# A change to a kernel

A Trainium2 kernel in Tile. Each change is traced through the code before it is run; then its result is given, and at the end why.

## The kernel

This version passes the check below. Parts that the changes do not touch are left out, as marked.

~~~python
import itertools
from contextlib import ExitStack
import concourse.bass as bass
import concourse.tile as tile
from concourse import mybir
from concourse.masks import make_identity
from concourse._compat import with_exitstack
F32 = mybir.dt.float32
BF16 = mybir.dt.bfloat16
FP8 = mybir.dt.float8e4
I32 = mybir.dt.int32
U8 = mybir.dt.uint8
# ... lines 13 to 15 left out
PSUM = bass.MemoryType.PSUM
P = 128
# ... lines 18 to 22 left out
def kernel_body(
# ... lines 24 to 38 left out
    e_bhh: bass.AP,
    n_wih: bass.AP,
    n_whh: bass.AP,
    n_bih: bass.AP,
    n_bhh: bass.AP,
    neigh_w: bass.AP,
    lin_w: bass.AP,
    out: bass.AP,
):
    nc = tc.nc
    N, F = x.shape
    NT = -(-N // P)
    FC = F // P
    HD = a1.shape[0] // 2
    H = F // HD
    K = gat_w.shape[0]
    GT = 4
    CB = 4
    W = GT * P
    CT = 32
# ... lines 59 to 70 stand in the diff
        return tc.tile_pool(name=name, bufs=bufs, reuse_waits="tile", **kw)
    const = ctx.enter_context(tc.tile_pool(name="const", bufs=1))
    xpool = ctx.enter_context(tc.tile_pool(name="xpool", bufs=1))
    small = ctx.enter_context(tc.tile_pool(name="small", bufs=4))
    dram = ctx.enter_context(tc.tile_pool(name="dram", bufs=1, space=bass.MemoryType.DRAM))
    ident = const.tile([P, P], F32, name="ident")
    make_identity(nc, ident)
    offdiag = const.tile([P, P], F32, name="offdiag")
    nc.vector.tensor_scalar(offdiag, ident, -1.0, 1.0, ALU.mult, ALU.add)
    offdiag_h = const.tile([P, P], BF16, name="offdiag_h")
    nc.vector.tensor_copy(offdiag_h, offdiag)
    neg_half = const.tile([P, 1], F32, name="neg_half")
    nc.gpsimd.memset(neg_half, -0.5)
# ... lines 84 to 98 stand in the diff
    st = xpool.tile([P, NT, 2, K], F32, name="st")
    e_col = xpool.tile([P, NT, K], F32, name="e_col")
    def moments(src, n):
        bst = small.tile([P, 6], F32, tag="bn_st", name="bn_st")
        nc.vector.bn_stats(bst[:n], src[:n])
        mv = small.tile([P, 2], F32, tag="bn_mv", name="bn_mv", bufs=12)
        nc.vector.bn_aggr(mv[:n], bst[:n])
        rstd = small.tile([P, 1], F32, tag="bn_rs", name="bn_rs", bufs=12)
        nc.vector.tensor_scalar(rstd[:n], mv[:n, 1:2], EPS, None, ALU.add)
        nc.gpsimd.tensor_tensor(rstd[:n], rstd[:n], neg_half[:n], ALU.pow)
        return mv[:n, 0:1], rstd[:n]
    def layernorm(dst, src, n):
        mean, rs = moments(src, n)
        nc.vector.tensor_scalar(dst[:n], src[:n], mean, rs, ALU.subtract, ALU.mult)
    def transposed(ps, pool, src, n, tag):
        pt = ps.tile([P, 4, P], F32, tag="tr", name="tr")
        for f in range(FC):
            nc.tensor.transpose(pt[:, f, :n], src[:n, f * P : (f + 1) * P], ident[:n, :n])
        dst = pool.tile([P, FC, P], F32, tag=tag, name=tag)
        nc.scalar.copy(dst[:, :, :n], pt[:, :FC, :n])
        return dst
    def rows_of_columns(ps, dst, col, n):
        m = dst.shape[1]
        pt = ps.tile([P, 4, P], F32, tag="tr", name="tr")
# ... lines 123 to 132 left out
    def load_block(pool, lo, hi, b, bufs):
        c0, c1 = blocks[b]
        s = pool if bufs is None else pool.tile([P, CB, W], F32, tag="blk", name="blk", bufs=bufs)
        for t in range(lo, hi):
            n, at = sz(t), (t - lo) * P
            nc.sync.dma_start(s[:, : c1 - c0, at : at + n], adj_t[t, :, c0:c1, :n])
            if c0 <= t < c1:
                d = s[:, t - c0, at : at + n]
                nc.gpsimd.tensor_tensor(d, d, offdiag[:, :n], ALU.mult)
        return s
# ... lines 143 to 145 left out
    def weights(pool, name, w, queue=nc.sync):
        wt = pool.tile([P, w.shape[0] // P, w.shape[1]], F32, name=name)
        queue.dma_start(wt, w.rearrange("(c p) j -> p c j", p=P))
        return wt
    def layer2_end(ps, pool, lwn, t, y):
        n = sz(t)
        xt = transposed(ps, pool, y, n, "xt")
        pz = ps.tile([P, 2 * F], F32, tag="pz", name="pz")
        for f in range(FC):
            nc.tensor.matmul(pz[:n], xt[:, f, :n], lwn[:, f, :], start=(f == 0), stop=(f == FC - 1))
        nc.scalar.copy(h3[t][:n], pz[:n, F:])
        nc.vector.tensor_tensor(y[:n], y[:n], pz[:n, :F], ALU.add)
        nc.gpsimd.dma_start(y3_d[t], y[:n])
    def gru_columns(pool, b, bih, bhh):
        raw = pool.tile([P, 2, 3 * FC], F32, tag="braw", name="braw", bufs=2)
        for i, src in enumerate((bih, bhh)):
            nc.scalar.dma_start(raw[:, i], src.rearrange("(c p) -> p c", p=P))
        nc.vector.tensor_tensor(raw[:, 0, : 2 * FC], raw[:, 0, : 2 * FC], raw[:, 1, : 2 * FC], ALU.add)
        nc.vector.tensor_scalar(
            b[:, 0:2].rearrange("p a c -> p (a c)"), raw[:, 0, : 2 * FC], 0.5, None, ALU.mult
# ... lines 166 to 180 stand in the diff
        w = width(lo, hi)
        acc = [ps_s.tile([P, W], F32, tag="s", name="s") for f in range(FC)]
        for bi, (c0, c1) in enumerate(blocks):
            s = load_block(*((eblk, lo, hi, bi, 4) if loads % 5 else (early, lo, hi, bi, None)))
            loads += 1
            for c2 in range(c0, c1, 2):
                for f in range(FC):
                    for c in range(c2, min(c2 + 2, c1)):
                        nc.tensor.matmul(
                            acc[f][:, :w], xs[c][:, f * P : (f + 1) * P], s[:, c - c0, :w],
                            start=(c == 0), stop=(c == NT - 1),
                        )
                yield c2
        supt = eblk.tile([P, FC, W], F32, tag="supt", name="supt", bufs=2)
        for f in range(FC):
            nc.scalar.copy(supt[:, f, :w], acc[f][:, :w])
        edges.append((g, supt))
    uw = const.tile([P, FC, K], F32, name="uw")
    lwn_d = dram.tile([P, FC, 2 * F], F32, name="lwn_d")
    def load_lwn(pool):
        lwn = pool.tile([P, FC, 2 * F], F32, name="lwn", bufs=1)
        nc.sync.dma_start(lwn, lwn_d)
        return lwn
    b_edge, b_node = (const.tile([P, 4, FC], F32, name=f"bcol{i}") for i in range(2))
    negative = const.tile([P, NT], F32, name="negative")
    nc.gpsimd.memset(negative, 0.0)
    TILES = P // CT
# ... lines 208 to 220 left out
    if True:
# ... lines 222 to 230 left out
        if True:
            def load_fall(dst, g, queue):
                at, w = spans[g][0] * P, width(*spans[g])
                off = at - spans[g - g % 2][0] * P
                queue.dma_start(dst[:, :, off : off + w], bcast_rows(fall_d, at, w))
            def layer1_projection(pool, t):
                n = sz(t)
                xt = transposed(ps_t, pool, xs[t], n, "xt")
# ... lines 239 to 251 left out
                pf = ps_t.tile([P, 4, P], F32, tag="tr", name="pf")
# ... lines 253 to 261 left out
            with pool("l0", 2) as l0:
# ... lines 263 to 280 left out
                with pool("prep", side="right") as prep:
                    a1_b = prep.tile([P, 2 * HD], F32, name="a1_b")
                    nc.scalar.dma_start(a1_b, bcast(a1, 2 * HD))
                    for f in range(FC):
                        for s in range(2):
                            tmp = prep.tile([P, H, HD], F32, tag="t1", name="t1")
# ... lines 287 to 292 left out
                            at = s * (H + F)
                            nc.vector.tensor_reduce(w1_a[:, f, at : at + H], tmp, AX.X, ALU.add)
                    for k in range(K):
                        wk = weights(prep, f"wk{k}", gat_w[k], nc.scalar)
# ... lines 297 to 305 left out
                    accs = [ps_acc.tile([P, 512], F32, tag="acc", name="acc") for _ in range(ahead)]
# ... lines 307 to 324 left out
                    acc = ps_acc.tile([P, 512], F32, tag="acc", name="acc")
# ... lines 326 to 333 left out
                    for o in range(FC):
                        pt = ps_t.tile([P, 4, P], F32, tag="tr", name="pt")
# ... lines 336 to 338 left out
                    for i in range(FC):
                        pt = ps_m.tile([P, 2 * F], F32, tag="pm", name="pt")
# ... lines 341 to 354 left out
                for t in range(ahead + 1, NT):
                    s = load_strip(l0, t)
                    last, acc = acc, ps_acc.tile([P, 512], F32, tag="acc", name="acc")
# ... lines 358 to 364 left out
            if True:
                banks = [range(g, min(g + TILES, len(spans))) for g in range(0, len(spans), TILES)]
# ... lines 367 to 373 left out
                def edge_part(t, m):
                    for b, w, acc in zip(banks, bw, pu):
                        for j, g in enumerate(b):
                            at = spans[g][0] * P
# ... lines 378 to 381 left out
                def edge_logits(pool, rows):
                    evs = rows.tile([P, len(banks), W], F32, tag="supt", name="evs", bufs=2)
                    for b, w, acc in zip(banks, bw, pu):
                        full = len(b) * CT
                        parts = pool.tile([P, W], F32, tag="parts", name="parts")
                        nc.scalar.copy(parts[:full, :w], acc[:full, :w])
                        pe = ps_t.tile([P, 4, P], F32, tag="tr", name="pe").rearrange("p i q -> p (i q)")
                        nc.tensor.matmul(
                            pe[: K * TILES, :w], add_parts[:full].rearrange("p k j -> p (k j)"), parts[:full, :w],
                            start=True, stop=True,
                        )
                        ev = evs[: K * TILES, b.start // TILES]
                        nc.scalar.copy(ev[:, :w], pe[: K * TILES, :w])
                        nc.vector.scalar_tensor_tensor(ev[:, :w], ev[:, :w], ALPHA, ev[:, :w], ALU.mult, ALU.max)
                        pc = ps_t.tile([P, 4, P], F32, tag="tr", name="pc")
                        for i in range(w // P):
                            nc.tensor.transpose(
                                pc[:, i, : K * TILES], ev[:, i * P : (i + 1) * P], ident[: K * TILES, : K * TILES]
# ... lines 400 to 406 stand in the diff
                            )
                def layer1_end(pool, t, s, sums, dens):
                    n = sz(t)
                    at = (t - [lo for lo, hi in spans if hi > t][0]) * P
                    pt = ps_t.tile([P, 4, P], F32, tag="tr", name="tr")
                    for q in range(H // 2):
                        nc.tensor.transpose(pt[:n, q, :], sums[q][s][:, at : at + n], ident)
                    nc.tensor.transpose(pt[:n, H // 2, :], dens[s][:, at : at + n], ident)
                    nc.gpsimd.tensor_tensor(xs[t][:n], xs[t][:n], beta_b[:n], ALU.add)
                    yield
                    rden = small.tile([P, H // 2, 2], F32, tag="rdenh", name="rdenh")
                    totals = pt[:n, H // 2, :].rearrange("p (q i c) -> p q i c", i=2, c=CT)[:, :, :, CT - 1]
                    if s == 0:
                        nc.vector.reciprocal(rden[:n], totals)
                    else:
                        for q in range(H // 2):
                            nc.vector.reciprocal(rden[:n, q], totals[:, q ^ s])
                    o = pool.tile([P, F], F32, tag="o", name="o", bufs=len(ended))
                    nc.vector.tensor_tensor(
                        o[:n].rearrange("p (h d) -> p h d", d=HD),
                        pt[:n, : H // 2, :].rearrange("p q (i d) -> p (q i) d", d=HD),
                        rden[:n].rearrange("p q i -> p (q i)")[:, :, None].to_broadcast([n, H, HD]),
                        ALU.mult,
                    )
                    mean, rs = moments(o, n)
                    nc.vector.scalar_tensor_tensor(o[:n], o[:n], mean, gamma_b[:n], ALU.subtract, ALU.mult)
                    yield
                    nc.vector.scalar_tensor_tensor(o[:n], o[:n], rs, xs[t][:n], ALU.mult, ALU.add)
                    mean, rs = moments(o, n)
                    yield
                    nc.vector.tensor_scalar(xs[t][:n], o[:n], mean, rs, ALU.subtract, ALU.mult)
                def mask_row(m, t):
                    nc.scalar.copy(m[:, :N], mask[:, t, :])
# ... lines 440 to 448 stand in the diff
                    nc.vector.tensor_tensor(own, own, offdiag_h[:n, :n], ALU.mult)
                    pm = ps_t.tile([P, 4, P], F32, tag="tr", name="pm")
                    for f in range(FC):
                        nc.tensor.matmul(
                            pm[:n, 0, :K], xt[:, f, :n], uw[:, f, :], start=(f == 0), stop=(f == FC - 1)
                        )
                    u = small.tile([P, K], F32, tag="u", name="u")
                    nc.scalar.copy(u[:n], pm[:n, 0, :K])
                    left = u[:n]
                    for i in range(3):
                        part = u_parts[:n, t, i * K : (i + 1) * K]
                        split.tensor_copy(part, left)
                        if i < 2:
                            r = small.tile([P, K], F32, tag="u_left", name="u_left")
                            split.tensor_tensor(r[:n], left, part, ALU.subtract)
                            left = r[:n]
                    for _ in range(gap):
                        yield
# ... lines 467 to 480 left out
                for g in range(0, len(spans), 2):
                    segs = spans[g : g + 2]
                    at, w = segs[0][0] * P, width(segs[0][0], segs[-1][1])
                    if g >= 4:
                        falls.append(fallp.tile([P, H, 2 * W], F32, tag="fall_b", name="fall_b"))
# ... lines 486 to 490 left out
                    def step(c):
# ... lines 492 to 498 left out
                        if q == 1 and c % 2 == 0 and c // 2 < len(halves):
                            t = ended[c // 2][0]
                            rows = two_rows[t % 2]
# ... lines 502 to 507 left out
                    for q in range(H // 2):
                        acc = [ps_acc.tile([P, W], F32, tag="acc", name="acc") for _ in segs]
                        den = ps_acc.tile([P, W], F32, tag="acc", name="den")
# ... lines 511 to 539 left out
                        got = []
# ... lines 541 to 549 left out
                def more(n):
# ... lines 551 to 568 left out
                ends = [layer1_end(tail, *a) for a in ended]
# ... lines 570 to 581 left out
            pt = ps_t.tile([P, 4, P], F32, tag="tr", name="pl")
# ... lines 583 to 587 left out
    def gru_t(ps, pool, dst, xt_in, ht, w, wih, whh, b):
        for j in range(FC):
            got = {}
            for i, nm in enumerate(("r", "z", "h", "n")):
                lo = min(i, 2) * F + j * P
                terms = []
                if nm != "n":
                    terms += [(whh[:, f, lo : lo + P], ht[:, f, :w]) for f in range(FC)]
                if nm != "h":
                    terms += [(wih[:, f, lo : lo + P], xt_in[:, f, :w]) for f in range(FC)]
                g = ps.tile([P, W], F32, tag="gate", name="gate")
                for q, (lt, rt) in enumerate(terms):
                    nc.tensor.matmul(g[:, :w], lt, rt, start=(q == 0), stop=(q == len(terms) - 1))
                if nm == "n":
                    got[nm] = g
                else:
                    s = pool.tile([P, W], F32, tag=f"g_{nm}", name=f"g_{nm}")
                    nc.scalar.activation(
                        s[:, :w], g[:, :w], AF.Identity if nm == "h" else AF.Tanh,
                        scale=0.5, bias=b[:, i, j : j + 1],
                    )
                    got[nm] = s
            r, z, h, n = got["r"][:, :w], got["z"][:, :w], got["h"][:, :w], got["n"][:, :w]
            nc.vector.scalar_tensor_tensor(r, r, 1.0, h, ALU.add, ALU.mult)
            nc.vector.tensor_tensor(r, r, n, ALU.add)
            nc.scalar.activation(r, r, AF.Tanh, bias=b[:, 3, j : j + 1])
            nc.vector.tensor_tensor(h, ht[:, j, :w], r, ALU.subtract)
            nc.vector.scalar_tensor_tensor(z, z, 1.0, h, ALU.add, ALU.mult)
            nc.vector.scalar_tensor_tensor(dst[:, j, :w], z, 0.5, r, ALU.mult, ALU.add)
    def store_stats(ps, pool, lo, hi):
        at, w = lo * P, width(lo, hi)
        pt = ps.tile([P, 4, P], F32, tag="tr", name="pst")
        for t in range(lo, hi):
            n = sz(t)
            nc.tensor.transpose(
                pt[: 2 * K, t - lo, :n], st[:n, t].rearrange("p i k -> p (i k)"), ident[:n, :n]
# ... lines 624 to 630 stand in the diff
        with (
            pool("e_rows", side="right") as rows,
            pool("ps_e", 1, space=PSUM) as ps_e,
            pool("ps_g", 4, space=PSUM) as ps_g,
        ):
            nc.vector.reciprocal(rdeg, rdeg)
# ... lines 637 to 663 stand in the diff
                nc.vector.scalar_tensor_tensor(
                    dtmp[:n, :n], blk, 1.0, ident[:n, :n], ALU.mult, ALU.mult, accum_out=diag[:n, t : t + 1]
                )
                nc.vector.tensor_tensor(blk, blk, offdiag[:n, :n], ALU.mult)
                none = rows.tile([P, N], BF16, tag="none", name="none", bufs=2)
                nc.vector.tensor_scalar(none[:n], a[:n], 0.0, NEG_INF, ALU.is_equal, ALU.mult)
                for k in range(K):
                    z = rows.tile([P, N], F32, tag="z", name="z", bufs=3)
                    nc.vector.tensor_tensor_reduce(
                        out=z[:n], in0=e_b[:n, k, :], in1=none[:n], scale=-1.0, scalar=HIGHEST,
                        op0=ALU.add, op1=ALU.min, accum_out=st[:n, t, 0, k : k + 1],
                    )
                    den = small.tile([P, 1], F32, tag="den", name="den")
                    nc.scalar.activation(
                        z[:n], z[:n], AF.Exp, scale=-1.0, bias=st[:n, t, 0, k : k + 1], accum_out=den[:n]
# ... lines 679 to 801 stand in the diff
                n = sz(t)
                s = load_strip(l3, t)
                o = l3.tile([P, F], F32, tag="o", name="o")
                nc.sync.dma_start(o[:n], y3_d[t])
                acc = ps_3.tile([P, 512], F32, tag="acc", name="acc")
                strip_matmul(acc[:n, :F], s, n, lambda c: h3[c])
                nc.vector.scalar_tensor_tensor(
                    o[:n], acc[:n, :F], rdeg[:n, t : t + 1], o[:n], ALU.mult, ALU.add
                )
                layernorm(o, o, n)
                nc.gpsimd.dma_start(out[t * P : t * P + n, :], o[:n])
    layer3()
    def layer2_signed():
        TG = 4
        groups = [range(g, min(g + TG, NT)) for g in range(0, NT, TG)]
        stack = ExitStack()
        work = stack.enter_context(tc.tile_pool(name="work", bufs=2))
        keep = stack.enter_context(tc.tile_pool(name="l2keep", bufs=1))
        gwork = stack.enter_context(tc.tile_pool(name="gwork", bufs=1))
        ps_acc = stack.enter_context(tc.tile_pool(name="ps_acc", bufs=2, space=PSUM))
        ps_t = stack.enter_context(tc.tile_pool(name="ps_t", bufs=1, space=PSUM))
        ps_m = stack.enter_context(tc.tile_pool(name="ps_m", bufs=1, space=PSUM))
        edge_d = [dram.tile([sz(t), F], F32, name=f"edge{t}") for t in range(NT)]
        def attend(acc, p, n, rhs, ptp):
            for g in groups:
                pt = ps_t.tile([P, TG, P], F32, tag="tr", name="tr")
                sb = ptp.tile([P, TG, P], F32, tag="pt", name="pt", bufs=2)
# ... lines 829 to 835 left out
        def gru(pool, xt_in, ht, h, n, w):
            wih, whh, bias = w
            rz = ps_m.tile([P, 2 * F], F32, tag="rz", name="rz")
            nh = ps_m.tile([P, 2 * F], F32, tag="nh", name="nh")
            terms = [(xt_in[:, f, :n], wih[:, f, :]) for f in range(FC)]
# ... lines 841 to 864 left out
        def gru_weights(pool, wih, whh, bih, bhh):
            got = [weights(pool, "wih", wih), weights(pool, "whh", whh)]
            bias = pool.tile([P, 4 * F], F32, name="bias")
# ... lines 868 to 875 left out
        e_b = keep.tile([P, 2 * K, N], F32, name="e_b")
        with tc.tile_pool(name="l2u", bufs=1) as l2u:
            uvw = l2u.tile([P, FC, 4 * K], F32, name="uvw")
            for k in range(K):
                wk = weights(l2u, f"wk{k}", gat_w[k])
# ... lines 881 to 889 left out
            for t in range(NT):
                n = sz(t)
                xt = transposed(ps_t, work, xs[t], n, "xt")
                pm = ps_m.tile([P, 2 * F], F32, tag="rz", name="pm")
# ... lines 894 to 898 left out
        with tc.tile_pool(name="l2a", bufs=1) as l2a:
            w_edge = gru_weights(l2a, e_wih, e_whh, e_bih, e_bhh)
            for t in range(NT):
# ... lines 902 to 904 left out
                acc = ps_acc.tile([P, 512], F32, tag="acc", name="acc")
# ... lines 906 to 926 left out
                xt = transposed(ps_t, work, xs[t], n, "xt")
                g = gru(gwork, supt, xt, xs[t], n, w_edge)
                nc.sync.dma_start(edge_d[t], g[:n])
        with tc.tile_pool(name="l2b", bufs=1) as l2b:
            lwn = load_lwn(l2b)
            w_node = gru_weights(l2b, n_wih, n_whh, n_bih, n_bhh)
            wk = l2b.tile([P, K, FC, F], F32, name="wk")
# ... lines 934 to 954 left out
                ykt = gwork.tile([P, K, FC, P], F32, tag="ykt", name="ykt")
# ... lines 956 to 966 left out
                    acc = ps_acc.tile([P, 512], F32, tag="acc", name="acc")
# ... lines 968 to 970 left out
                    pt = ps_t.tile([P, TG, P], F32, tag="tr", name="tr")
# ... lines 972 to 1007 left out
def kernel(**inputs):
# ... lines 1009 to 1023 left out
    for name in _INS:
        a = _np.ascontiguousarray(given[name].T if name in _TRANSPOSED else given[name])
        arrays[f"in_{name}_dram"] = a
        args.append(
            nc.dram_tensor(f"in_{name}_dram", a.shape, _mybir.dt.from_np(a.dtype), kind="ExternalInput").ap()
        )
    args.append(nc.dram_tensor("out_0_dram", (n, f), F32, kind="ExternalOutput").ap())
# ... lines 1031 to 1034 left out
~~~

## The check

Each version is built for the chip and then run in the instruction-level simulator with its race detector on. The run must end, and the outputs must be finite and agree with the reference within bounds. A version can fail by a data race, a semaphore race, a deadlock, NaN or inf, wrong values, a read of memory that it has not written, or a refusal by the build. The simulator fills memory that was never written with NaN and refuses most reads of bytes that still belong to an earlier tile. Tile gives a tile its slot at its first write; tiles of one tag take their slots in the order in which the code first writes them, while other ready work may be reordered; a deadlock over slots is found when the kernel is built. The race detector takes semaphore waits and drains, with what follows from them, as order. Queue order serves between TensorE's matmuls and transposes, except in the row-tile case below; on another engine it does not order a compute instruction's write after an earlier compute instruction's read, whatever the distance. It also counts as data races, when nothing orders them, two engines on one PSUM bank and 32-partition quadrant, reads included; two matmuls from different row tiles of one tiling mode into one bank and quadrant; and two Pool instructions in which different Q7 cores both read or both write the same 16 partitions, the cores being counted from each operand's start partition. A wait on an engine's compute instruction covers its earlier compute instructions. Most reads of SBUF or PSUM bytes last written under another tensor's name are refused, padding included.

## Change 1, to the kernel above

~~~diff
--- before.py
+++ after.py
@@ -59,12 +59,20 @@
     sizes = [NT // -(-NT // GT) + (i < NT % -(-NT // GT)) for i in range(-(-NT // GT))]
     spans = [(sum(sizes[:i]), sum(sizes[: i + 1])) for i in range(len(sizes))]
     blocks = [(c, min(c + CB, NT)) for c in range(0, NT, CB)]
+    NH, MH = N // 2, NT // 2
+    units = [(a, min(W, NH - a)) for a in range(0, NH, W)]
     def sz(i):
         return min(P, N - i * P)
     def width(lo, hi):
         return min(hi * P, N) - lo * P
     def bcast(row, n):
         return bass.AP(tensor=row.tensor, offset=row.offset, ap=[[0, P], [1, n]])
+    def pieces(lo, w):
+        while w:
+            t, a = divmod(lo, P)
+            b = min(P, a + w)
+            yield t, a, b
+            lo, w = lo + b - a, w - (b - a)
     def bcast_rows(d, lo, n):
         return bass.AP(tensor=d.tensor, offset=d.offset + lo, ap=[[0, P], [d.shape[1], d.shape[0]], [1, n]])
     def pool(name, bufs=1, **kw):
@@ -84,15 +92,20 @@
     xs = [xpool.tile([P, F], F32, name=f"x{t}") for t in range(NT)]
     nc.gpsimd.memset(xs[NT - 1], 0.0)
     turn = xpool.tile([P, NT * F], F32, name="turn")
-    x0 = h3 = [turn[:, t * F : (t + 1) * F] for t in range(NT)]
+    x0 = [turn[:, t * F : (t + 1) * F] for t in range(NT)]
+    ends_at = [max(u for u, (a, w) in enumerate(units) for h in range(2) for p in pieces(h * NH + a, w) if p[0] == t) for t in range(NT)]
+    by_end = sorted(range(NT), key=lambda t: ends_at[t])
+    h3 = [turn[:, by_end.index(t) * F : (by_end.index(t) + 1) * F] for t in range(NT)]
     nc.gpsimd.memset(x0[NT - 1], 0.0)
     row = turn[:, NT * F - N :]
     early = row[:, : CB * W].rearrange("p (c w) -> p c w", w=W)
     row2 = turn[:, :N]
     fall_d = dram.tile([H, N], F32, name="fall_d")
-    st_d = dram.tile([2 * K, N], F32, name="st_d")
+    st_d = [dram.tile([2 * K, 2, W], F32, name=f"st_{u}") for u in range(len(units))]
+    e_d = dram.tile([K, N], F32, name="e_d")
     y3_d = [dram.tile([sz(t), F], F32, name=f"y3_{t}") for t in range(NT)]
-    xt_d = [dram.tile([P, FC, W], F32, name=f"xt_{g}") for g in range(len(spans))]
+    xt_d = dram.tile([P, FC, N], F32, name="xt_d")
+    edge_d = dram.tile([P, FC, N], F32, name="edge_d")
     rdeg = xpool.tile([P, NT], F32, name="rdeg")
     nc.gpsimd.memset(rdeg, 1.0)
     diag = xpool.tile([P, NT], F32, name="diag")
@@ -166,15 +179,12 @@
         )
         nc.vector.tensor_scalar(b[:, 2], raw[:, 1, 2 * FC :], 0.5, None, ALU.mult)
         nc.vector.tensor_copy(b[:, 3], raw[:, 0, 2 * FC :])
-    def load_xt(pool, g):
-        w = width(*spans[g])
-        dst = pool.tile([P, FC, W], F32, tag="xt2", name="xt2")
-        nc.sync.dma_start(dst[:, :, :w], xt_d[g][:, :, :w])
+    def load_columns(pool, d, lo, w, tag, bufs=1):
+        dst = pool.tile([P, FC, W], F32, tag=tag, name=tag, bufs=bufs)
+        nc.sync.dma_start(dst[:, :, :w], d[:, :, lo : lo + w])
         return dst
-    edge_d = [dram.tile([P, FC, W], F32, name=f"edget{g}") for g in range(len(spans))]
     loads = 0
     edges = []
-    e_rows = {}
     def edge_sums(eblk, ps_s, g):
         nonlocal loads
         lo, hi = spans[g]
@@ -400,7 +410,8 @@
                             )
                         for j, g in enumerate(b):
                             lo, hi = spans[g]
-                            e_rows[g] = (ev, j)
+                            gw = width(lo, hi)
+                            nc.gpsimd.dma_start(e_d[:, lo * P : lo * P + gw], ev[j : K * TILES : TILES, :gw])
                             nc.vector.tensor_copy(
                                 e_col[:, lo:hi, :],
                                 pc[:, : hi - lo, : K * TILES].rearrange("p i (k j) -> p i k j", j=TILES)[:, :, :, j],
@@ -440,9 +451,7 @@
                 def layer1_logits(pool, t, m, fill, split, gap):
                     n = sz(t)
                     xt = transposed(ps_t, pool, xs[t], n, "xt")
-                    g = [hi > t for _, hi in spans].index(True)
-                    at = (t - spans[g][0]) * P
-                    nc.gpsimd.dma_start(xt_d[g][:, :, at : at + n], xt[:, :, :n])
+                    nc.gpsimd.dma_start(xt_d[:, :, t * P : t * P + n], xt[:, :, :n])
                     fill(m, t)
                     yield
                     own = m[:n, t * P : t * P + n]
@@ -624,7 +633,12 @@
             )
         sr = pool.tile([2 * K, W], F32, tag="sr", name="sr")
         nc.scalar.copy(sr[:, :w], pt.rearrange("p t n -> p (t n)")[: 2 * K, :w])
-        nc.gpsimd.dma_start(st_d[:, at : at + w], sr[:, :w])
+        for u, (a, uw) in enumerate(units):
+            for h in range(2):
+                c0, c1 = max(at, h * NH + a), min(at + w, h * NH + a + uw)
+                if c0 < c1:
+                    off = c0 - h * NH - a
+                    nc.gpsimd.dma_start(st_d[u][:, h, off : off + c1 - c0], sr[:, c0 - at : c1 - at])
     for s in (fall_stack, mask_stack, m_stack, ps_t_stack):
         s.close()
     with pool("e_work") as ework:
@@ -637,27 +651,19 @@
             wih, whh = weights(ework, "wih", e_wih), weights(ework, "whh", e_whh)
             e_b = rows.tile([P, K, N], F32, name="e_b")
             for k in range(K):
-                for g, (lo, hi) in enumerate(spans):
-                    at, w = lo * P, width(lo, hi)
-                    ev, j = e_rows[g]
-                    r = k * TILES + j
-                    pb = ps_g.tile([P, W], F32, tag="gate", name="pb")
-                    nc.tensor.matmul(
-                        pb[:, :w], ident[: K * TILES, r : r + 1].to_broadcast([K * TILES, P]), ev[:, :w],
-                        start=True, stop=True,
-                    )
-                    if k == 0 and g % 2:
-                        nc.vector.tensor_copy(e_b[:, k, at : at + w], pb[:, :w])
-                    else:
-                        nc.scalar.copy(e_b[:, k, at : at + w], pb[:, :w])
+                nc.scalar.dma_start(e_b[:, k], bcast(e_d[k], N))
             for _ in ahead:
                 pass
-            def row_stats(t):
+            order = sorted(range(NT), key=lambda t: (
+                min(u for u, (a, w) in enumerate(units) for h in range(2) for p in pieces(h * NH + a, w) if p[0] == t), t
+            ))
+            def row_stats(i):
+                t = order[i]
                 n = sz(t)
                 a = row2
-                if t % 2:
+                if i % 2:
                     a = rows.tile([P, N], F32, tag="arow", name="arow")
-                if t:
+                if i:
                     load_row(nc.gpsimd, a, t)
                 blk = a[:n, t * P : t * P + n]
                 dtmp = rows.tile([P, P], F32, tag="dtmp", name="dtmp")
@@ -679,123 +685,267 @@
                     )
                     nc.vector.reciprocal(st[:n, t, 1, k : k + 1], den[:n])
             def edge(g, supt, xt):
-                w = width(*spans[g])
+                at, w = spans[g][0] * P, width(*spans[g])
                 yt = ework.tile([P, FC, W], F32, tag="yt", name="yt")
                 gru_t(ps_g, ework, yt, supt, xt, w, wih, whh, b_edge)
-                nc.scalar.dma_start(edge_d[g][:, :, :w], yt[:, :, :w])
+                nc.scalar.dma_start(edge_d[:, :, at : at + w], yt[:, :, :w])
+            stored = 0
+            def store_rows(done):
+                nonlocal stored
+                while stored < done:
+                    n = 1
+                    while n < 4 and stored + n < done and order[stored + n] == order[stored] + n:
+                        n += 1
+                    store_stats(ps_e, rows, order[stored], order[stored] + n)
+                    stored += n
             for g, (lo, hi) in enumerate(spans):
-                for t in range(lo, hi):
-                    row_stats(t)
+                for i in range(lo, hi):
+                    row_stats(i)
                 last = g + 1 == len(spans)
                 if last:
-                    for i in range(g):
-                        store_stats(ps_e, rows, *spans[i])
-                    edges[-1] += (load_xt(ework, g),)
+                    store_rows(lo)
+                    edges[-1] += (load_columns(ework, xt_d, lo * P, width(lo, hi), "xt2", 2),)
                 else:
                     for c in edge_sums(eblk, ps_s, g + 1):
                         if c == CB * (CB - 1):
-                            edges[-1] += (load_xt(ework, g),)
+                            edges[-1] += (load_columns(ework, xt_d, lo * P, width(lo, hi), "xt2", 2),)
                 edge(*edges.pop(0))
-            store_stats(ps_e, rows, *spans[-1])
+            store_rows(NT)
     eblk_stack.close()
     with (
-        pool("n_first", side="right") as nfirst,
-        pool("n_work") as nwork,
-        pool("ps_a", 4, space=PSUM) as ps_a,
-        pool("ps_n", 1, space=PSUM) as ps_n,
-        pool("ps_g", 2, space=PSUM) as ps_g,
+        pool("n_right", side="right") as nright,
+        pool("n_left") as nleft,
+        ExitStack() as ps_stack,
     ):
-        def load_stats(lo, w):
-            st_b = nfirst.tile([P, 2 * K, W], F32, tag="st_b", name="st_b", bufs=2)
-            nc.sync.dma_start(st_b[:, :, :w], bcast_rows(st_d, lo * P, w))
-            return st_b
+        banks = ps_stack.enter_context(pool("ps_f", 1, space=PSUM, side="right"))
+        ps_a = ps_stack.enter_context(pool("ps_a", 1, space=PSUM))
+        node_w = lwn = None
+        loaded = 0
+        def bank():
+            return banks.tile([P, W], F32, tag="bank", name="bank")
+        def load_stats(u, k, i):
+            w = units[u][1]
+            dst = nleft.tile([P, 2, W], F32, tag=f"st{i}", name=f"st{i}", bufs=2 - i)
+            d = st_d[u][i * K + k]
+            src = bass.AP(tensor=d.tensor, offset=d.offset, ap=[[0, P], [W, 2], [1, w]])
+            nc.sync.dma_start(dst[:, :, :w], src)
+            return dst
+        def load_blocks(u, c):
+            nonlocal loaded
+            a, w = units[u]
+            if loaded % 3 == 2:
+                s = turn[:, NT * F - 4 * w :].rearrange("p (m h w) -> p m h w", m=2, h=2)
+            else:
+                s = nleft.tile([P, 2, 2, W], F32, tag="blk", name="blk", bufs=2)
+            loaded += 1
+            for h in range(2):
+                at = 0
+                for t, lo, hi in pieces(h * NH + a, w):
+                    nc.sync.dma_start(s[:, :, h, at : at + hi - lo], adj_t[t, :, c : NT : MH, lo:hi])
+                    if t % MH == c:
+                        d = s[:, t // MH, h, at : at + hi - lo]
+                        nc.gpsimd.tensor_tensor(d, d, offdiag[:, lo:hi], ALU.mult)
+                    at += hi - lo
+            return s
+        st_k = load_stats(0, 0, 0)
+        ts = []
+        def x_sums(c):
+            tt = nleft.tile([P, 4, P], F32, name=f"t{c}")
+            b11, b12 = xs[c][:, :P], xs[c][:, P:]
+            b21, b22 = xs[c + MH][:, :P], xs[c + MH][:, P:]
+            nc.gpsimd.tensor_tensor(tt[:, 0], b12, b11, ALU.subtract)
+            nc.gpsimd.tensor_tensor(tt[:, 1], b22, tt[:, 0], ALU.subtract)
+            nc.gpsimd.tensor_tensor(tt[:, 2], b12, b22, ALU.subtract)
+            nc.gpsimd.tensor_tensor(tt[:, 3], b21, tt[:, 1], ALU.subtract)
+            ts.append(tt)
         def load_weights():
-            wih, whh = weights(nwork, "wih", n_wih), weights(nwork, "whh", n_whh)
+            wih, whh = weights(nleft, "wih", n_wih), weights(nleft, "whh", n_whh)
             nonlocal lwn
-            lwn = load_lwn(nwork)
-            wk = nwork.tile([P, K, FC, F], F32, name="wk")
+            lwn = load_lwn(nleft)
+            wk = nleft.tile([P, K, FC, F], F32, name="wk")
             for k in range(K):
                 nc.sync.dma_start(wk[:, k], gat_w[k].rearrange("(c p) j -> p c j", p=P))
             return wih, whh, wk
-        def node(g, ykt):
-            lo, hi = spans[g]
-            w = width(lo, hi)
-            wih, whh, wk = node_w
-            yt = nwork.tile([P, FC, W], F32, tag="yt", name="yt")
-            est = nwork.tile([P, FC, W], F32, tag="est", name="est")
-            et = nwork.tile([P, FC, W], F32, tag="et", name="et")
-            nc.sync.dma_start(et[:, :, :w], edge_d[g][:, :, :w])
+        def project(k, y, est, w):
+            for h in range(2):
+                for j in range(FC):
+                    pw = bank()
+                    for f in range(FC):
+                        nc.tensor.matmul(
+                            pw[:, :w], node_w[2][:, k, f, j * P : (j + 1) * P], y[:, f, h, :w],
+                            start=(f == 0), stop=(f == FC - 1),
+                        )
+                    e = est[h][:, j, :w]
+                    if k == 0:
+                        nc.scalar.mul(e, pw[:, :w], 1.0 / K)
+                    else:
+                        nc.vector.scalar_tensor_tensor(e, pw[:, :w], 1.0 / K, e, ALU.mult, ALU.add)
+                    yield
+        def cell(est, xt, yt, w):
+            wih, whh, _ = node_w
             for j in range(FC):
-                pw = ps_g.tile([P, W], F32, tag="gate", name="gate")
-                for i in range(K * FC):
-                    k, f = divmod(i, FC)
-                    nc.tensor.matmul(
-                        pw[:, :w], wk[:, k, f, j * P : (j + 1) * P], ykt[:, k, f, :w],
-                        start=(i == 0), stop=(i == K * FC - 1),
-                    )
-                nc.scalar.mul(est[:, j, :w], pw[:, :w], 1.0 / K)
-            xt = load_xt(nwork, g)
-            gru_t(ps_g, nwork, yt, est, xt, w, wih, whh, b_node)
-            nc.vector.tensor_tensor(yt[:, :, :w], yt[:, :, :w], et[:, :, :w], ALU.add)
-            return yt
-        def node_rows(t, at, yt):
+                got = {}
+                for i, nm in ((0, "r"), (2, "h"), (3, "n"), (1, "z")):
+                    lo = min(i, 2) * F + j * P
+                    terms = []
+                    if nm != "n":
+                        terms += [(whh[:, f, lo : lo + P], xt[:, f, :w]) for f in range(FC)]
+                    if nm != "h":
+                        terms += [(wih[:, f, lo : lo + P], est[:, f, :w]) for f in range(FC)]
+                    g = bank()
+                    for q, (lt, rt) in enumerate(terms):
+                        nc.tensor.matmul(g[:, :w], lt, rt, start=(q == 0), stop=(q == len(terms) - 1))
+                    if nm == "n":
+                        nc.scalar.activation(yt[:, j, :w], g[:, :w], AF.Identity, bias=b_node[:, 3, j : j + 1])
+                    else:
+                        s = nleft.tile([P, W], F32, tag=f"g_{nm}", name=f"g_{nm}")
+                        nc.scalar.activation(
+                            s[:, :w], g[:, :w], AF.Identity if nm == "h" else AF.Tanh,
+                            scale=0.5, bias=b_node[:, i, j : j + 1],
+                        )
+                        got[nm] = s
+                    yield
+                r, z, h, n = got["r"][:, :w], got["z"][:, :w], got["h"][:, :w], yt[:, j, :w]
+                nc.vector.scalar_tensor_tensor(r, r, 1.0, h, ALU.add, ALU.mult)
+                nc.vector.tensor_tensor(r, r, n, ALU.add)
+                nc.scalar.activation(r, r, AF.Tanh)
+                nc.vector.tensor_tensor(h, xt[:, j, :w], r, ALU.subtract)
+                nc.vector.scalar_tensor_tensor(z, z, 1.0, h, ALU.add, ALU.mult)
+                nc.vector.scalar_tensor_tensor(n, z, 0.5, r, ALU.mult, ALU.add)
+        shared = {}
+        def node_rows(t, src):
             n = sz(t)
-            pt = ps_n.tile([P, 4, P], F32, tag="tr", name="tr")
+            pt = bank()
             for f in range(FC):
-                nc.tensor.transpose(pt[:n, f, :], yt[:, f, at : at + n], ident)
-            y = nwork.tile([P, F], F32, tag="y", name="y", bufs=2)
+                nc.tensor.transpose(pt[:n, f * P : (f + 1) * P], src[:, f, :n], ident)
+            y = nleft.tile([P, F], F32, tag="y", name="y", bufs=3)
             nc.vector.scalar_tensor_tensor(
-                y[:n], pt[:n, :FC, :].rearrange("p f q -> p (f q)"), diag[:n, t : t + 1], xs[t][:n],
-                ALU.mult, ALU.add,
+                y[:n], pt[:n, :F], diag[:n, t : t + 1], xs[t][:n], ALU.mult, ALU.add,
             )
             layernorm(y, y, n)
             return t, y
-        def node_ends(last):
-            lo, hi = spans[last[0]]
-            yt = node(*last)
-            y = None
-            for t in range(lo, hi):
-                done, y = y, node_rows(t, (t - lo) * P, yt)
-                if done:
-                    layer2_end(ps_n, nwork, lwn, *done)
-                yield
-            layer2_end(ps_n, nwork, lwn, *y)
-        last = node_w = lwn = ends = None
-        for g, (lo, hi) in enumerate(spans):
-            w = width(lo, hi)
-            st_b = load_stats(lo, w)
-            blks = {}
+        def rows_turned(t, y):
+            n = sz(t)
+            pt = bank()
+            for f in range(FC):
+                nc.tensor.transpose(pt[:, f * P : f * P + n], y[:n, f * P : (f + 1) * P], ident[:n, :n])
+            xt = nleft.tile([P, FC, P], F32, tag="xt", name="xt", bufs=2)
+            nc.scalar.copy(xt[:, :, :n], pt.rearrange("p (f q) -> p f q", q=P)[:, :FC, :n])
+            return t, y, xt
+        def rows_end(t, y, xt):
+            n = sz(t)
+            pz = bank()
+            for f in range(FC):
+                nc.tensor.matmul(pz[:n], xt[:, f, :n], lwn[:, f, :], start=(f == 0), stop=(f == FC - 1))
+            nc.scalar.copy(h3[t][:n], pz[:n, F:])
+            nc.vector.tensor_tensor(y[:n], y[:n], pz[:n, :F], ALU.add)
+            nc.gpsimd.dma_start(y3_d[t], y[:n])
+        def node(u, est):
+            a, w = units[u]
+            nxt = None
+            for h in range(2):
+                lo = h * NH + a
+                xt, et = nxt or [load_columns(nleft, d, lo, w, tag) for d, tag in ((xt_d, "xt2"), (edge_d, "et"))]
+                yt = nleft.tile([P, FC, W], F32, tag="yt", name="yt")
+                yield from cell(est[h], xt, yt, w)
+                nc.vector.tensor_tensor(yt[:, :, :w], yt[:, :, :w], et[:, :, :w], ALU.add)
+                tiles, at = [], 0
+                for t, c0, c1 in pieces(lo, w):
+                    src = yt[:, :, at : at + c1 - c0]
+                    at += c1 - c0
+                    if c1 - c0 < sz(t):
+                        first = t not in shared
+                        if first:
+                            shared[t] = nleft.tile([P, FC, P], F32, name=f"yt{t}")
+                        nc.gpsimd.tensor_copy(shared[t][:, :, c0:c1], src)
+                        if first:
+                            continue
+                        src = shared[t]
+                    tiles.append((t, src))
+                got, turned = [], []
+                for i in range(len(tiles) + 2):
+                    if i < len(tiles):
+                        got.append(node_rows(*tiles[i]))
+                        yield
+                    if i >= 2:
+                        rows_end(*turned[i - 2])
+                        yield
+                    if 0 < i <= len(tiles):
+                        turned.append(rows_turned(*got[i - 1]))
+                        yield
+                    if i == 1 and h == 0:
+                        nxt = [load_columns(nleft, d, NH + a, w, tag) for d, tag in ((xt_d, "xt2"), (edge_d, "et"))]
+        urgent, later = [], []
+        def between():
+            for q in (urgent, later):
+                while q:
+                    if next(q[0], q) is not q:
+                        return
+                    q.pop(0)
+        for u, (_, w) in enumerate(units):
+            est = [nleft.tile([P, FC, W], F32, tag="est", name="est", bufs=3) for h in range(2)]
             for k in range(K):
-                acc = [ps_a.tile([P, W], F32, tag="acc", name="acc") for f in range(FC)]
-                for bi, (c0, c1) in enumerate(blocks):
-                    if k == 0:
-                        blks[bi] = load_block(nfirst, lo, hi, bi, 8)
-                    for c in range(c0, c1):
-                        p = nwork.tile([P, W], F32, tag="p", name="p", bufs=5)
-                        nc.vector.tensor_scalar(
-                            p[:, :w], st_b[:, k, :w], e_col[:, c, k : k + 1], 0.0, ALU.add, ALU.min
-                        )
-                        nc.scalar.activation(p[:, :w], p[:, :w], AF.Exp)
-                        nc.vector.tensor_tensor(p[:, :w], p[:, :w], blks[bi][:, c - c0, :w], ALU.mult)
-                        for f in range(FC):
-                            nc.tensor.matmul(
-                                acc[f][:, :w], xs[c][:, f * P : (f + 1) * P], p[:, :w],
-                                start=(c == 0), stop=(c == NT - 1),
-                            )
-                    if k == 1 and ends:
-                        next(ends, None)
-                if k == 0:
-                    if last:
-                        ends = node_ends(last)
-                        next(ends)
-                    else:
+                m1 = ps_a.tile([P, W], F32, tag="m1", name="m1")
+                m26, m75, m43 = (ps_a.tile([P, 2, W], F32, tag=nm, name=nm) for nm in ("m26", "m75", "m43"))
+                for c in range(MH):
+                    if u == 0 and k == 0:
+                        x_sums(c)
+                    blk = load_blocks(u, c)
+                    pa = []
+                    for i in range(2):
+                        p = nright.tile([P, 2, W], F32, tag=f"p{i}", name=f"p{i}", bufs=3)
+                        at = c + i * MH
+                        nc.scalar.activation(p[:, :, :w], st_k[:, :, :w], AF.Exp, bias=e_col[:, at, k : k + 1])
+                        nc.vector.scalar_tensor_tensor(p[:, :, :w], p[:, :, :w], 1.0, blk[:, i, :, :w], ALU.min, ALU.mult)
+                        pa += [p[:, 0, :w], p[:, 1, :w]]
+                    a11, a21, a12, a22 = pa
+                    s = nright.tile([P, 3, W], F32, tag="s", name="s", bufs=2)
+                    s1, s2, s4 = (s[:, i, :w] for i in range(3))
+                    nc.vector.tensor_tensor(s1, a21, a22, ALU.add)
+                    nc.vector.tensor_tensor(a21, a21, a11, ALU.subtract)
+                    nc.vector.tensor_tensor(s2, s1, a11, ALU.subtract)
+                    nc.vector.tensor_tensor(s4, a12, s2, ALU.subtract)
+                    tt = ts[c]
+                    for i, (dst, lt, rt) in enumerate((
+                        (m1, xs[c][:, :P], a11),
+                        (m26[:, 0], xs[c + MH][:, :P], a12),
+                        (m75[:, 0], tt[:, 2], a21),
+                        (m75[:, 1], tt[:, 0], s1),
+                        (m26[:, 1], tt[:, 1], s2),
+                        (m43[:, 0], tt[:, 3], a22),
+                        (m43[:, 1], xs[c + MH][:, P:], s4),
+                    )):
+                        nc.tensor.matmul(dst[:, :w], lt, rt, start=(c == 0), stop=(c == MH - 1))
+                        if i in (2, 5):
+                            between()
+                    if u == 0 and k == 0 and c == 2:
                         node_w = load_weights()
-                    ykt = nwork.tile([P, K, FC, W], F32, tag="ykt", name="ykt")
+                    if c == MH - 3:
+                        rz = load_stats(u, k, 1)
+                        more = (u, k + 1) if k + 1 < K else (u + 1, 0)
+                        if more[0] < len(units):
+                            st_k2 = load_stats(*more, 0)
+                st_k = st_k2
+                t1 = nleft.tile([P, W], F32, tag="t1", name="t1")
+                nc.scalar.copy(t1[:, :w], m1[:, :w])
+                y = nleft.tile([P, FC, 2, W], F32, tag="yk", name="yk")
+                yq = y.rearrange("p f h w -> p (f h) w")[:, :, :w]
+                nc.vector.tensor_tensor(
+                    yq[:, 0::3], t1[:, None, :w].to_broadcast([P, 2, w]), m26[:, :, :w], ALU.add
+                )
+                nc.vector.tensor_tensor(
+                    yq[:, 1:3], yq[:, 3:4].to_broadcast([P, 2, w]), m75[:, :, :w], ALU.add
+                )
+                nc.vector.tensor_tensor(yq[:, 3], yq[:, 1], m75[:, 1, :w], ALU.add)
+                nc.vector.tensor_tensor(yq[:, 1:3], yq[:, 1:3], m43[:, :, :w], ALU.add)
                 for f in range(FC):
-                    nc.vector.tensor_tensor(ykt[:, k, f, :w], acc[f][:, :w], st_b[:, K + k, :w], ALU.mult)
-            last = (g, ykt)
-        for _ in node_ends(last):
-            pass
+                    nc.vector.tensor_tensor(y[:, f, :, :w], y[:, f, :, :w], rz[:, :, :w], ALU.mult)
+                urgent.append(project(k, y, est, w))
+            later.append(node(u, est))
+        ps_stack.close()
+        banks = ps_stack.enter_context(pool("ps_end", 8, space=PSUM))
+        while urgent or later:
+            between()
     def layer3():
         with pool("l3", 2, side="right") as l3, pool("ps_3", 3, space=PSUM) as ps_3:
             for t in range(NT):
~~~

### Trace

1. The diff, in order.
   - Setup: adds `NH`, `MH`, `units` and `pieces`.
   - `turn`: `h3` is permuted by `by_end`.
   - DRAM: `st_d` is split per unit; `e_d`, `xt_d` and `edge_d` become full-width tensors.
   - `load_columns` replaces `load_xt`; tag `xt2` has 2 buffers in `ework`.
   - `edge_logits` stores `ev` to `e_d`; `e_rows` and the `pb` matmuls go.
   - `store_stats` cuts its rows by unit.
   - `row_stats` follows `order`; `store_rows` stores runs of at most 4 tiles.
   - Node phase: rewritten with pools `nright` and `nleft`, PSUM tags `bank`, `m1`, `m26`, `m75`, `m43`, seven products per pair of source tiles, generators `project`, `cell` and `node`, and finally an 8-buffer PSUM pool.

2. Sizes. N is not printed. `FC` must be 2, because `xs[c][:, P:]` feeds 128-column products. For a hand run take N = 2708: NT = 22, MH = 11, NH = 1354, and units (0,512), (512,512), (1024,330). Every source pair is c and c+11, so `c : NT : MH` names two blocks.

3. Does `h3` get overwritten by the block loads in `turn`? `turn` holds 5632 floats. At w = 512 the region is 3584 to 5632, slots 14 up. Seven tiles end in unit 0 (0-3, 11-13) and take slots 0-6. Unit 1 ends eight (4-7, 14-17), slots 7-14. Their rows run in unit 2, whose region starts at 5632-1320 = 4312, above slot 14's end at 3840. Slots 15 up are written after unit 2's blocks have been read. No overlap of live data.

4. Is `ev[j : K * TILES : TILES, :gw]` a legal DMA source? The step is in dim 0 and the last dim is contiguous; the later-dim partition fault of the Trainium skill's DMA page does not arise. Rows j, j+4, ... are k*TILES+j, which the removed matmul selected as `r`. Each span writes its columns of `e_d`, so `bcast(e_d[k], N)` reads written bytes.

5. Statistics. For N = 2708, `order` is 0-3, 10-14, 4-7, 15-18, 8, 9, 19-21. Its first entry is 0, which matches `if i:` skipping a load for the row already in `row2`. Runs of up to four consecutive tiles go to `store_stats`, and the max/min cut gives `off` in 0..w. Both halves of every unit are filled before `load_stats` reads them with step W between halves. Closed.

6. The algebra. `tt` holds T1 = b12-b11, T2 = b22-T1, -T3 = b12-b22 and -T4 = b21-T2. `s1` reads `a21` before the in-place subtraction makes it -S3. Products: M1, M2, M7 = (-T3)(-S3), M5, M6, -M4 and M3. `yq[:, 0::3]` gives q0 = M1+M2 and q3 = M1+M6. Then q1 = q3+M7 and q2 = q3+M5; q3 = q1+M5; q1 gains -M4 and q2 gains M3. These are the four outputs with index 2f+h. Correct. Each instruction has one PSUM input, as the Trainium skill's PSUM page demands.

7. PSUM. `m1` takes 1 bank and the three pairs 2 each, 7 in all; `bank` makes 8. Each half of a pair has its own 2 KiB bank, so no `start` clears a neighbour. The end pool opens after both are closed.

8. Does `est` with 3 slots stall? Unit 1's second `est` takes the slot of unit 0's first. `between` runs 22 times per k; the last `project` takes 4, leaving 18 for `node`. The 8 steps of `cell` on half 0 fit, so the reads of unit 0's `est[0]` come in code before the second tile's first write in k = 1. Unit 2 is alike. `yk` is read by the 4 `project` steps at the start of the next k. `st0` has 2 slots for current and next. All close.

9. `xt2`, `et` and `yt` in `nleft` have one slot. `nxt` is loaded at i == 1, after the half-0 cell and the `et` add. `yt` of half 1 is first written after the half-0 rows. The shared tiles 10, 14 and 18 receive their two pieces (0..74 and 74..128) before use. Closed.

10. Is `exp` before the clamp safe? A large positive sum gives inf, then `min` with 1.0 gives 1 and the mask multiplies it. Whether a sum reaches that size depends on unprinted `HIGHEST` and the data; a minor possibility.

11. Tags in `nleft`, whose default is `bufs=1`. Explicit tags: `st0`, `st1`, `blk`, `g_r`, `g_h`, `g_z`, `y`, `xt`, `xt2`, `et`, `yt`, `est`, `t1`, `yk`. Tiles with a name alone: `wih`, `whh`, `lwn`, `wk`, `yt{t}` and `tt = nleft.tile([P, 4, P], F32, name=f"t{c}")`. At c = 1 that name is `t1`. What tag does a tile without a tag have? `xs = [xpool.tile([P, F], F32, name=f"x{t}") ...]` in a pool of one buffer keeps all its tiles alive together, and so do `bcol{i}`. Those work only when the given name separates the slots, so the name serves as the tag. Then `ts[1]` and `t1 = nleft.tile([P, W], F32, tag="t1", name="t1")` share tag `t1` with one slot. Both take 2048 bytes.

12. Following that slot. `x_sums(1)` writes `ts[1]` first, at u = 0, k = 0, c = 1. `ts` is built only then, and `tt = ts[c]` is read at c = 1 of every k and unit, to the end of the loop. After c = 10 of the first k, `nc.scalar.copy(t1[:, :w], m1[:, :w])` is the first write of `t1` and needs the slot. Release of `ts[1]` needs its last reader, a matmul of the last unit. Before it, the k = 1 matmul with `start` into tag `m1` (one buffer) needs the old `m1` released, which needs the very copy that waits for the slot. The cycle is copy, slot, `ts[1]` release, later matmuls, `m1` release, copy. Reordering ready work does not open it, and it needs only MH above 1 and K of 2 or more.

13. Weighing. The arithmetic, DRAM layouts, `turn` overlay and other rings hold up. The tag clash between `ts[1]` and `t1` is met on every schedule, and is found while slots are allocated in the build, ahead of any numeric effect of step 10. The remaining doubt is the tag a tile gets from its name, inferred from `xs`. Expected: a deadlock over the slot of tag `t1`.

Verdict before the run: it deadlocks (chance of passing: 22 in 100).

### Result

The version deadlocked.

~~~text
DeadlockException: Deadlock detected!
Tile t1_6268 (needed by I-6269, InstTensorCopy from kernel.py::930) is waiting for a slot of tag 't1' (without tag= or offset=, a tile's tag is its name) of pool 'n_left' (bufs=1); all of that tag's slots are held by t1_5920.
Tile p0_6397 (needed by I-6398, InstActivation from kernel.py::898) is waiting for a slot of tag 'p0' (without tag= or offset=, a tile's tag is its name) of pool 'n_right' (bufs=3); all of that tag's slots are held by p0_6292, p0_6330, p0_6368.
Tile m1_6277 (needed by I-6303, InstMatmult from kernel.py::918) is waiting for a slot of tag 'm1' (without tag= or offset=, a tile's tag is its name) of pool 'ps_a' (bufs=1); all of that tag's slots are held by m1_5881.
Tile m26_6278 (needed by I-6304, InstMatmult from kernel.py::918) is waiting for a slot of tag 'm26' (without tag= or offset=, a tile's tag is its name) of pool 'ps_a' (bufs=1); all of that tag's slots are held by m26_5882.
Tile m75_6279 (needed by I-6305, InstMatmult from kernel.py::918) is waiting for a slot of tag 'm75' (without tag= or offset=, a tile's tag is its name) of pool 'ps_a' (bufs=1); all of that tag's slots are held by m75_5883.
Tile m43_6280 (needed by I-6312, InstMatmult from kernel.py::918) is waiting for a slot of tag 'm43' (without tag= or offset=, a tile's tag is its name) of pool 'ps_a' (bufs=1); all of that tag's slots are held by m43_5884.
Tile p1_6400 (needed by I-6401, InstActivation from kernel.py::898) is waiting for a slot of tag 'p1' (without tag= or offset=, a tile's tag is its name) of pool 'n_right' (bufs=3); all of that tag's slots are held by p1_6295, p1_6333, p1_6371.
Tile s_6374 (needed by I-6375, InstTensorTensor from kernel.py::904) is waiting for a slot of tag 's' (without tag= or offset=, a tile's tag is its name) of pool 'n_right' (bufs=2); all of that tag's slots are held by s_6298, s_6336.
[cut]
~~~

## Trying a fix

Step 12 found this: `t1_6268`, the PSUM copy's tile, waits in `n_left` for the one slot of tag `t1`, held by `t1_5920`, which is `ts[1]`. A repair must separate them; the short-lived copy can take a ring slot of `s`, which adds no space.

~~~diff
--- before.py
+++ after.py
@@ -927,5 +927,5 @@
                             st_k2 = load_stats(*more, 0)
                 st_k = st_k2
-                t1 = nleft.tile([P, W], F32, tag="t1", name="t1")
+                t1 = nright.tile([P, 3, W], F32, tag="s", name="s", bufs=2)[:, 0]
                 nc.scalar.copy(t1[:, :w], m1[:, :w])
                 y = nleft.tile([P, FC, 2, W], F32, tag="yk", name="yk")
~~~

The copy now waits only for the matmuls and adds on an earlier `s`, and it is read at once by the add into `yq[:, 0::3]`, so `m1` is released and the cycle opens. No other name in `n_left` meets `t{c}`. The footprint does not grow, but whether it already fits beside left-out tiles is unseen. Overflow, or a race or wrong value in the rewritten node phase that the deadlock hid, is the main risk. Chance of passing: 77 in 100.

The patched version produced NaN or inf.

~~~text
NonfiniteError: dt.float32@st0_5877_set:[[1024, 128], [1, 1024]]_acted has 1497 nonfinite elements, 1.142120361328125%
~~~

### A second try, on top of the first

The build now passes the slot of `t1`; the deadlock is gone and the fault of step 10 shows. The message names the Exp that reads `st0_5877`, viewed as 1024 values on 128 partitions: 1497 of 131072 results are nonfinite, 1.14 %. A bad statistic would spoil a column of 128, a bad `e_col` entry a row of 1024, and no union of those gives 1497, so single sums overflow. `st_k` carries the negated maximum over a target's neighbours; a source outside them can exceed it by more than fp32 `exp` holds. The change moved the minimum behind `AF.Exp`, as `ALU.min` with 1.0, too late for the activation's own result. The removed code clamped the sum at 0.0 first, and a repair can do so too. No other printed Exp lacks a bound.

~~~diff
--- before.py
+++ after.py
@@ -896,6 +896,9 @@
                         p = nright.tile([P, 2, W], F32, tag=f"p{i}", name=f"p{i}", bufs=3)
                         at = c + i * MH
-                        nc.scalar.activation(p[:, :, :w], st_k[:, :, :w], AF.Exp, bias=e_col[:, at, k : k + 1])
-                        nc.vector.scalar_tensor_tensor(p[:, :, :w], p[:, :, :w], 1.0, blk[:, i, :, :w], ALU.min, ALU.mult)
+                        nc.vector.tensor_scalar(
+                            p[:, :, :w], st_k[:, :, :w], e_col[:, at, k : k + 1], 0.0, ALU.add, ALU.min
+                        )
+                        nc.scalar.activation(p[:, :, :w], p[:, :, :w], AF.Exp)
+                        nc.vector.tensor_tensor(p[:, :, :w], p[:, :, :w], blk[:, i, :, :w], ALU.mult)
                         pa += [p[:, 0, :w], p[:, 1, :w]]
                     a11, a21, a12, a22 = pa
~~~

Every Exp argument is now at most 0, so each result lies in 0 to 1, and the product with the mask has the value the old order meant. No tile, slot or byte is added, and `p` is rewritten in place as in the removed code. What the stop hid is the rest of the node phase: the seven-product sums, the half-tile joins and the overlay in `turn`. The trace closed these by hand, but wrong values or a race there remain possible. Chance of passing: 82 in 100.

The patched version passed the check.

The two edits together cure both faults; the patched version was not run on a chip. The run after the first try shows the slot cycle gone; the pass confirms both edits together. "waits only for the matmuls and adds on an earlier `s`" leaves out the products that write `m1`, which the copy reads. The second edit gives up the addition folded into the activation's `bias` and the fused minimum and product. The copy now takes a turn in the ring of `s`. Renaming `t{c}` would also open the slot cycle, but it needs one more slot of 2048 bytes per partition, and whether that fits is not shown. It would leave the overflow of the exponential.

## Why change 1 failed

Without `tag=` or `offset=`, a tile's tag is its name; the message prints this rule. Before the change, pool `n_work` held no tiles named in a loop as `t{c}`, and each product read its accumulator straight from PSUM, so no evacuation tile could meet such a name.

The second fault has its own rule. The check refuses a nonfinite result of an activation at the activation itself, so a bound must stand before an exponential that can overflow. In real arithmetic `min(exp(s), 1)` equals `exp(min(s, 0))`, but only the second keeps the intermediate value finite. The removed lines had that order, with `0.0, ALU.add, ALU.min` ahead of `AF.Exp`. An infinity of the first form would become 1 in the next instruction, so this stop alone does not show that the outputs would have been wrong.

On a chip. The build stops while the instructions are being ordered, so no program exists and nothing reaches a chip.

The trace in hindsight. The forecast was right, by the real cause: steps 11 and 12 decide the case and hold. Step 11's rule that the name serves as tag was inferred from `xs`; the message confirms it. Step 10 saw the second fault but asked whether the final value would be safe, not whether the activation's own result would be finite, and called it a minor possibility. The run after the first try shows that sums of that size occur. Steps 2, 3, 5, 8 and 9 rest on the assumed N = 2708. The patched version passed, which agrees with their conclusions but does not show that size.

To carry over. When a change adds untagged tiles with names built in a loop to a pool, expand the names and compare them with every other tag of that pool. Where two match, they share that tag's slots: check whether the tile whose slot the newer one needs is still read after the newer one's first write. When a clamp moves behind an exponential, check the exponential's own result for overflow, not just the value after the clamp.
